# A change to a kernel

A Trainium2 kernel in raw Bass. Each change is traced through the code before it is run; then its result is given, and at the end why.

## The kernel

This version passes the check below. Parts that the changes do not touch are left out, as marked.

~~~python
from contextlib import ExitStack
import concourse.bass as bass
import numpy as np
from concourse import mybir
F32 = mybir.dt.float32
F32R = mybir.dt.float32r
U32 = mybir.dt.uint32
ALU = mybir.AluOpType
ACT = mybir.ActivationFunctionType
P = 128
EPS = 1e-5
TWO_PI_HI = 6.28125
TWO_PI_LO = float(np.float32(2 * np.pi - 6.28125))
INV_TWO_PI = float(np.float32(1 / (2 * np.pi)))
ROUND = float(1.5 * 2**23)
PI_BELOW = 3.1415925
def lrpe_block_kernel(nc, x, w_qkvu_t, b_qkvu, w_out_t, b_out, theta, ln_w, ln_b,
                      w_r_t, w_k_t, w_v_t, mu_r, mu_k, consts, out):
    B, N, D = x.shape
    C = D // P
    BLK = 512
    T = BLK // P
    NP = N // BLK
    NT = N // P
    G = 64
    SMALL_LOADS = 8
    assert B == 2 and D == 2 * P and T == 4
    x_v = x.rearrange("b (p t i) c -> b p i t c", t=T, i=P)
    out_v = out.rearrange("b (p t i) c -> b p i t c", t=T, i=P)
    with ExitStack() as ctx:
        def sb(name, shape, dt=F32, stack=None):
            return (stack or ctx).enter_context(nc.sbuf_tensor(name, shape, dt))
        def sem(name):
            return ctx.enter_context(nc.semaphore(name))
        xn_t = sb("xn_t", [P, C, B, 1 + N])
        q_t = sb("q_t", [P, C, B, N])
        rot_t = sb("rot_t", [P, 2, C, N])
        mix_hi = sb("mix_hi", [P, 4, C, D], F32R)
        mix_lo = sb("mix_lo", [P, 4, C, D], F32R)
        const = sb("const", [P, P + G + NT])
        cols = sb("cols", [P, 6 * C])
        neg_half = sb("neg_half", [P, T])
        neg_one = sb("neg_one", [P, T])
        eps = sb("eps", [P, T])
        half_pi = sb("half_pi", [P, 1])
        tick = sb("tick", [P, 1])
        stats = sb("stats", [P, T, 6])
        mv = sb("mv", [P, 2, T, 2])
        rstd = sb("rstd", [P, 2, T])
        nmr = sb("nmr", [P, 2, T])
        ident, mask, pos = const[:, 0:P], const[:, P:P + G], const[:, P + G:P + G + NT]
        bq, bu, lnw, lnb, mur, muk = (cols[:, C * i:C * i + C] for i in range(6))
        one = ExitStack()
# ... lines 54 to 56 left out
        w_lo = sb("w_lo", [P, C, 4 * D], F32R, stack=one)
        xn_hi = sb("xn_hi", [P, B, C, BLK], F32R, stack=one)
        xn_lo = sb("xn_lo", [P, B, C, BLK], F32R, stack=one)
        x_in = sb("x_in", [P, B, T, D], stack=one)
# ... lines 61 to 63 left out
        v_sb = sb("v_sb", [P, T, D], stack=one)
        u_out = sb("u_out", [P, B, C, BLK], stack=one)
        theta_bc = sb("theta_bc", [P, D], stack=one)
        b_v_bc = sb("b_v_bc", [P, D], stack=one)
        b_row = sb("b_row", [P, D], F32R, stack=one)
        ones_r = sb("ones_r", [P, P], F32R, stack=one)
        kv_acc = sb("kv_acc", [P, B, C, 2, G], stack=one)
        one.close()
        w_raw = w_stage[:].rearrange("p (c n) -> p c n", c=C)
        mix_raw = w_stage[:].rearrange("p (w c n) -> p w c n", w=4, c=C)
        b_raw = q_t[0:1, 0, 0, 0:D]
        two = ExitStack()
        kv_bd = sb("kv_bd", [P, B, 2, C, P], stack=two)
        q_rot = sb("q_rot", [P, 2, C, BLK], stack=two)
        diff = sb("diff", [P, C, BLK], stack=two)
        x_mix = sb("x_mix", [P, C, BLK], stack=two)
        xk_hi = sb("xk_hi", [P, C, BLK], F32R, stack=two)
        xk_lo = sb("xk_lo", [P, C, BLK], F32R, stack=two)
        xr_hi = sb("xr_hi", [P, C, BLK], F32R, stack=two)
        xr_lo = sb("xr_lo", [P, C, BLK], F32R, stack=two)
        k_relu = sb("k_relu", [P, BLK], stack=two)
        k_sq = sb("k_sq", [P, BLK], stack=two)
        ka_hi = sb("ka_hi", [P, C, BLK], F32R, stack=two)
        ka_lo = sb("ka_lo", [P, C, BLK], F32R, stack=two)
        z = sb("z", [P, T, D], stack=two)
        z_aff = sb("z_aff", [P, C, BLK], stack=two)
        u_in = sb("u_in", [P, C, BLK], stack=two)
        gated = sb("gated", [P, C, BLK], stack=two)
        g_hi = sb("g_hi", [P, C, BLK], F32R, stack=two)
        g_lo = sb("g_lo", [P, C, BLK], F32R, stack=two)
        r_tanh = sb("r_tanh", [P, T, D], stack=two)
        y = sb("y", [P, B, T, D], stack=two)
        x_res = sb("x_res", [P, B, T, D], stack=two)
        b_out_bc = sb("b_out_bc", [P, D], stack=two)
        two.close()
        u_dram = nc.dram_tensor("u_dram", [B, C, P, N], F32, kind="Internal").ap()
        bank = [ctx.enter_context(nc.psum_tensor(f"bank{i}", [P, BLK], F32)) for i in range(4)]
        pair_a = ctx.enter_context(nc.psum_tensor("pair_a", [P, 2, BLK], F32))
        pair_b = ctx.enter_context(nc.psum_tensor("pair_b", [P, 2, BLK], F32))
        k_ps, v_ps, rot_ps, kv_ps = bank
        xn_ps, qu_ps = pair_a, pair_b
        o_ps, z_ps = pair_a, pair_b
        kf_ps = bank[0]
        vf_ps = bank[1], bank[2]
        r_ps = bank[2], z_ps[:, 0]
        w_ps = bank[3], z_ps[:, 1]
        x_loaded = [sem(f"x_loaded{b}") for b in range(B)]
        w_loaded = [sem("w_kv_loaded"), sem("w_qu_loaded")]
# ... lines 112 to 114 left out
        bout_loaded = sem("bout_loaded")
# ... lines 116 to 121 left out
        mix_halved, mix_hi_ready, mix_lo_ready = sem("mix_halved"), sem("mix_hi_ready"), sem("mix_lo_ready")
        b_row_ready = sem("b_row_ready")
        u_spilled = [sem(f"u_spilled{b}") for b in range(B)]
        mv_ready, rstd_ready = sem("mv_ready"), sem("rstd_ready")
        xn_ready = sem("xn_ready")
        xn_transposed = sem("xn_transposed")
        xn_t_ready = sem("xn_t_ready")
# ... lines 129 to 131 left out
        q_proj, u_proj = sem("q_proj"), sem("u_proj")
        q_ready, u_ready = sem("q_ready"), sem("u_ready")
        k_rot_ready = sem("k_rot_ready")
        kv_done, kv_added = sem("kv_done"), sem("kv_added")
        rot_ready = sem("rot_ready")
        rot_transposed, rot_t_ready = sem("rot_transposed"), sem("rot_t_ready")
        kv_bd_zeroed = sem("kv_bd_zeroed")
        kv_turned, kv_bd_ready = sem("kv_turned"), sem("kv_bd_ready")
# ... lines 140 to 153 left out
        vf_done, rv_ready = sem("vf_done"), sem("rv_ready")
# ... lines 155 to 158 left out
        block = ctx.enter_context(nc.Block())
        def turns(eng, body):
            body(0, False)
            with eng.Fori(1, NP - 1) as p:
                body(p, False)
            body(NP - 1, True)
        def wait_for(eng, semaphore, count):
            if not (isinstance(count, int) and count <= 0):
                eng.wait_ge(semaphore, count)
        def unit(p, b):
            return 2 * p + b
        def next_unit(p, b):
            return (p, 1) if b == 0 else (p + 1, 0)
        def unit_before(p, b):
            return (p, 0) if b == 1 else (p - 1, 1)
        def has_before(p, b):
            return not (isinstance(p, int) and p == 0 and b == 0)
        def tokens(p, shift=0):
            return bass.ds(p * BLK + shift, BLK)
        @block.sync
        def _(sp):
            sp.dma_start(x_in[:, 0], x_v[0, 0]).then_inc(x_loaded[0], 16)
            w_v = w_qkvu_t.rearrange("(c p) n -> p c n", p=P)
            sp.dma_start(w_raw[:, :, 0:2 * D], w_v[:, :, 0:2 * D]).then_inc(w_loaded[0], 16)
            sp.dma_start(x_in[:, 1], x_v[1, 0]).then_inc(x_loaded[1], 16)
            sp.dma_start(w_raw[:, :, 2 * D:], w_v[:, :, 2 * D:]).then_inc(w_loaded[1], 16)
            sp.wait_ge(w_hi_ready, 2)
            sp.wait_ge(w_lo_ready, 2)
            for i, w in enumerate((w_r_t, w_k_t, w_v_t, w_out_t)):
                sp.dma_start(mix_raw[:, i], w.rearrange("(c p) n -> p c n", p=P)).then_inc(mix_loaded, 16)
            def phase1(p, last):
                for b in range(B):
                    u = unit(p, b)
                    if not last:
                        sp.wait_ge(xn_transposed, u + 1)
                        sp.dma_start(x_in[:, b], x_v[b, bass.ds(p + 1, 1)].rearrange("o i t c -> i (o t) c")
                                     ).then_inc(x_loaded[b], 16)
                    sp.wait_ge(u_ready, 2 * u + 2)
                    sp.dma_start(u_dram[b, :, :, tokens(p)].rearrange("c p n -> p c n"), u_out[:, b]
                                 ).then_inc(u_spilled[b], 16)
            turns(sp, phase1)
            for b in range(B):
                sp.wait_ge(u_spilled[b], 16 * NP)
            sp.wait_ge(kv_turned, B)
            sp.dma_start(b_out_bc[:], b_out.to_broadcast([P, D])).then_inc(bout_loaded, 16)
            def store(p, b, u):
                sp.wait_ge(y_ready, 2 * u + 2)
                sp.dma_start(out_v[b, bass.ds(p, 1)].rearrange("o i t c -> i (o t) c"), y[:, b]
                             ).then_inc(stored[b], 16)
            def phase2(p, last):
                for b in range(B):
                    u = unit(p, b)
                    wait_for(sp, y_part, 2 * (u - 1))
                    sp.dma_start(x_res[:, b], x_v[b, bass.ds(p, 1)].rearrange("o i t c -> i (o t) c")
                                 ).then_inc(res_loaded[b], 16)
                    wait_for(sp, gated_ready, 2 * u)
                    sp.dma_start(u_in[:], u_dram[b, :, :, tokens(p)].rearrange("c p n -> p c n")
                                 ).then_inc(u_loaded, 16)
                    if has_before(p, b):
                        store(*unit_before(p, b), u - 1)
            turns(sp, phase2)
            store(NP - 1, B - 1, B * NP - 1)
            for b in range(B):
                sp.wait_ge(stored[b], 16 * NP)
        @block.gpsimd
        def _(pool):
            nc.gpsimd.memset(neg_half[:], -0.5).then_inc(pool_step, 1)
            nc.gpsimd.memset(kv_acc[:], 0.0).then_inc(zeroed, 1)
            nc.gpsimd.memset(xn_t[:, :, :, 0:1], 0.0).then_inc(zeroed, 1)
            nc.gpsimd.memset(neg_one[:], -1.0).then_inc(pool_step, 1)
            nc.gpsimd.memset(eps[:], EPS).then_inc(pool_step, 1)
            pool.wait_ge(pool_step, 3)
            def rstd_of(b, ready, base):
                nc.gpsimd.tensor_tensor(rstd[:, b], mv[:, b, :, 1], eps[:], ALU.add).then_inc(pool_step, 1)
                nc.gpsimd.tensor_tensor(nmr[:, b], mv[:, b, :, 0], neg_one[:], ALU.mult).then_inc(pool_step, 1)
                pool.wait_ge(pool_step, base + 2)
                nc.gpsimd.tensor_tensor(rstd[:, b], rstd[:, b], neg_half[:], ALU.pow).then_inc(pool_step, 1)
                pool.wait_ge(pool_step, base + 3)
                nc.gpsimd.tensor_tensor(nmr[:, b], nmr[:, b], rstd[:, b], ALU.mult).then_inc(ready, 1)
            def phase1(p, last):
                for b in range(B):
                    u = unit(p, b)
                    pool.wait_ge(mv_ready, u + 1)
                    rstd_of(b, rstd_ready, 3 + 3 * u)
                    if isinstance(p, int) and p == 0:
                        half = slice(b * 2 * D, (b + 1) * 2 * D)
                        pool.wait_ge(w_hi_ready, b + 1)
                        nc.gpsimd.tensor_tensor(w_lo[:, :, half], w_raw[:, :, half], w_hi[:, :, half].bitcast(F32),
                                                ALU.subtract).then_inc(w_lo_ready, 1)
            turns(pool, phase1)
            pool.wait_ge(mix_hi_ready, 1)
            nc.gpsimd.tensor_tensor(mix_lo[:], mix_raw, mix_hi[:].bitcast(F32), ALU.subtract).then_inc(mix_lo_ready, 1)
            pool.wait_ge(rot_ready, 2 * NP)
            nc.gpsimd.memset(kv_bd[:], 0.0).then_inc(kv_bd_zeroed, 1)
            pool.wait_ge(mix_lo_ready, 1)
            pool.wait_ge(kv_added, B * NP)
            pool.wait_ge(xn_t_ready, B * NP)
            def make_diff(p, b, u):
                wait_for(pool, xr_raw_ready, u)
                nc.gpsimd.tensor_tensor(diff[:], xn_t[:, :, b, tokens(p, 1)], xn_t[:, :, b, tokens(p)],
                                        ALU.subtract).then_inc(diff_ready, 1)
            def xr_low(u):
                pool.wait_ge(xr_raw_ready, u + 1)
                pool.wait_ge(xr_split, 2 * u + 1)
                nc.gpsimd.tensor_tensor(xr_lo[:], x_mix[:], xr_hi[:].bitcast(F32), ALU.subtract).then_inc(xr_split, 1)
            make_diff(0, 0, 0)
            xr_low(0)
            pool.wait_ge(bout_loaded, 16)
            def add_residual(b, u, j):
                pool.wait_ge(xb_ready, u + 1)
                pool.wait_ge(rv_ready, 2 * u + j + 1)
                nc.gpsimd.tensor_tensor(y[:, b, 2 * j:2 * j + 2], y[:, b, 2 * j:2 * j + 2],
                                        x_res[:, b, 2 * j:2 * j + 2], ALU.add).then_inc(y_part, 1)
            def phase2(p, last):
                for b in range(B):
                    u = unit(p, b)
                    end = last and b == 1
                    if not end:
                        make_diff(*next_unit(p, b), u + 1)
                    if has_before(p, b):
                        add_residual(1 - b, u - 1, 1)
                    pool.wait_ge(mv2_ready, u + 1)
                    rstd_of(b, rstd2_ready, 3 + 3 * B * NP + 3 * u)
                    pool.wait_ge(res_loaded[b], 16 * (p + 1))
                    nc.gpsimd.tensor_tensor(x_res[:, b], x_res[:, b], b_out_bc[:].unsqueeze(1).to_broadcast([P, T, D]),
                                            ALU.add).then_inc(xb_ready, 1)
                    if not end:
                        xr_low(u + 1)
                    add_residual(b, u, 0)
            turns(pool, phase2)
            add_residual(B - 1, B * NP - 1, 1)
        @block.scalar
        def _(act):
            act.dma_start(const[:], consts).then_inc(consts_loaded, 16)
            act.dma_start(theta_bc[:], theta.to_broadcast([P, D])).then_inc(consts_loaded, 16)
            nc.scalar.preload_act_table_set("silu_and_others")
            act.dma_start(b_raw, b_qkvu[:, 0:D]).then_inc(small_loaded, 16)
            act.dma_start(b_v_bc[:], b_qkvu[:, D:2 * D].to_broadcast([P, D])).then_inc(small_loaded, 16)
            col = lambda a: a.rearrange("o (c p) -> p (o c)", p=P)
            with nc.allow_non_contiguous_dma(reason="six columns of a few hundred bytes"):
                for dst, src in ((bq, col(b_qkvu[:, 2 * D:3 * D])), (bu, col(b_qkvu[:, 3 * D:4 * D])),
                                 (lnw, col(ln_w)), (lnb, col(ln_b)), (mur, col(mu_r)), (muk, col(mu_k))):
                    act.dma_start(dst, src).then_inc(small_loaded, 16)
            def keep_xn_t(p, b, u):
                act.wait_ge(xn_transposed, u + 1)
                nc.scalar.activation(xn_t[:, :, b, tokens(p, 1)], xn_ps[:], ACT.Copy).then_inc(xn_t_ready, 1)
            def sin_cos(n):
                act.wait_ge(angle_step, 7 * (n + 1))
                nc.scalar.activation(rot[:, 1], angle[:, 0], ACT.Sin).then_inc(rot_ready, 1)
                nc.scalar.activation(rot[:, 0], angle[:, 1], ACT.Sin, bias=half_pi[:], scale=-1.0).then_inc(rot_ready, 1)
            def keep_rot_t(p, j, count):
                act.wait_ge(rot_transposed, count + 1)
                nc.scalar.activation(rot_t[:, j // C, j % C, tokens(p)], rot_ps[:], ACT.Copy).then_inc(rot_t_ready, 1)
            for i in range(2):
                act.wait_ge(w_loaded[i], 16)
# ... lines 314 to 319 left out
            act.wait_ge(b_row_ready, 1)
            def phase1(p, last):
                for b in range(B):
                    u = unit(p, b)
                    for j in range(2):
                        act.wait_ge(k_proj, 2 * u + j + 1)
                        if j == 0:
                            wait_for(act, k_rot_ready, 2 * u)
                        nc.scalar.activation(k_silu[:, 2 * j:2 * j + 2], k_ps[:].rearrange("p (t n) -> p t n", t=2),
                                             ACT.Silu).then_inc(k_silu_ready, 1)
# ... lines 330 to 334 left out
                    for c in range(C):
                        act.wait_ge(q_proj, 2 * u + c + 1)
                        nc.scalar.activation(q_t[:, c, b, tokens(p)], qu_ps[:, c], ACT.Silu, bias=bq[:, c:c + 1]
                                             ).then_inc(q_ready, 1)
                    for c in range(C):
                        act.wait_ge(u_proj, 2 * u + c + 1)
                        wait_for(act, u_spilled[b], 16 * p)
                        nc.scalar.activation(u_out[:, b, c], qu_ps[:, c], ACT.Identity, bias=bu[:, c:c + 1]
                                             ).then_inc(u_ready, 1)
                    keep_rot_t(p, 2 * b + 1, 4 * p + 2 * b + 1)
                    if last and b == 0:
# ... lines 346 to 349 left out
                if not last:
                    act.wait_ge(k_rot_ready, 2 * unit(p, 1) + 2)
                    sin_cos(p + 1)
            turns(act, phase1)
            def split_xr(u):
                act.wait_ge(xr_raw_ready, u + 1)
                wait_for(act, r_done, 2 * u)
                nc.scalar.activation(xr_hi[:], x_mix[:], ACT.Copy).then_inc(xr_split, 1)
            def split_xk(u):
                act.wait_ge(xk_raw_ready, u + 1)
                wait_for(act, kf_done, 2 * u)
                nc.scalar.activation(xk_hi[:], x_mix[:], ACT.Copy).then_inc(xk_split, 1)
            def gate(u, j):
                act.wait_ge(r_done, 2 * u + j + 1)
                wait_for(act, rv_ready, 2 * u)
                nc.scalar.activation(r_tanh[:, 2 * j:2 * j + 2], r_ps[j][:].rearrange("p (t n) -> p t n", t=2),
                                     ACT.Tanh, scale=0.5).then_inc(tanh_ready, 1)
            def split_gated(u):
                for c in range(C):
                    act.wait_ge(gated_ready, 2 * u + c + 1)
                    wait_for(act, w_done, 2 * u)
                    nc.scalar.activation(g_hi[:, c], gated[:, c], ACT.Copy).then_inc(g_hi_ready, 1)
            def phase2(p, last):
                for b in range(B):
                    u = unit(p, b)
                    end = last and b == 1
                    for c in range(C):
                        act.wait_ge(kf_done, 2 * u + c + 1)
                        wait_for(act, ka_hi_ready, 2 * u + c)
                        nc.scalar.activation(k_relu[:], kf_ps[:], ACT.Relu).then_inc(relu_done, 1)
                        act.wait_ge(relu_done, 2 * u + c + 1)
                        wait_for(act, ka_lo_ready, 2 * u + c)
                        nc.scalar.activation(k_sq[:], k_relu[:], ACT.Square).then_inc(k_sq_ready, 1)
                        wait_for(act, vf_done, 2 * u)
                        nc.scalar.activation(ka_hi[:, c], k_relu[:], ACT.Square).then_inc(ka_hi_ready, 1)
                        if c == 0 and has_before(p, b):
                            split_gated(u - 1)
                    gate(u, 0)
                    if not end:
                        split_xk(u + 1)
                    act.wait_ge(rstd2_ready, u + 1)
                    wait_for(act, z_transposed, u)
                    for t in range(T):
                        ins = nc.scalar.activation(z[:, t], o_ps[:, t // 2, (t % 2) * D:(t % 2 + 1) * D], ACT.Identity,
                                                   bias=nmr[:, b, t:t + 1], scale=rstd[:, b, t:t + 1])
                    ins.then_inc(z_ready, 1)
                    gate(u, 1)
                    if not end:
                        split_xr(u + 1)
                    for c in range(C):
                        act.wait_ge(z_transposed, u + 1)
                        wait_for(act, gated_ready, 2 * u)
                        nc.scalar.activation(z_aff[:, c], z_ps[:, c], ACT.Identity, bias=lnb[:, c:c + 1],
                                             scale=lnw[:, c:c + 1]).then_inc(aff_ready, 1)
            act.wait_ge(kv_added, B * NP)
            split_xk(0)
            split_xr(0)
            turns(act, phase2)
            split_gated(B * NP - 1)
        @block.vector
        def _(dve):
            count = [0]
            def then(ins):
                count[0] += 1
                ins.then_inc(dve_step, 1)
                dve.wait_ge(dve_step, count[0])
# ... lines 416 to 418 left out
            def stats1(p, b, u):
                dve.wait_ge(x_loaded[b], 16 * (p + 1))
                for t in range(T):
                    nc.vector.bn_stats(stats[:, t], x_in[:, b, t]).then_inc(stats_ready, 1)
                dve.wait_ge(stats_ready, T * (u + 1))
                nc.vector.memset(tick[:], 0.0)
                for t in range(T):
                    ins = nc.vector.bn_aggr(mv[:, b, t], stats[:, t])
                ins.then_inc(mv_ready, 1)
            def norm1(b, u):
                dve.wait_ge(rstd_ready, u + 1)
                for t in range(T):
                    ins = nc.vector.tensor_scalar(x_in[:, b, t], x_in[:, b, t], mv[:, b, t, 0:1], rstd[:, b, t:t + 1],
                                                  ALU.subtract, ALU.mult)
                ins.then_inc(xn_ready, 1)
            def split(p, b, u):
                dve.wait_ge(xn_t_ready, u + 1)
                wait_for(dve, u_proj, 2 * (u - 1))
                nc.vector.tensor_copy(xn_hi[:, b], xn_t[:, :, b, tokens(p, 1)]).then_inc(split_ready, 1)
                dve.wait_ge(split_ready, 2 * u + 1)
                nc.vector.tensor_tensor(xn_lo[:, b], xn_t[:, :, b, tokens(p, 1)], xn_hi[:, b].bitcast(F32),
                                        ALU.subtract).then_inc(split_ready, 1)
            ANGLE_STEPS = 7
            def angles(n, first, end):
                a, k = angle[:, 0], angle[:, 1]
                steps = (
                    lambda: nc.vector.tensor_tensor(a, theta_bc[:].unsqueeze(1).to_broadcast([P, T, D]),
                                                    pos[:, bass.ds(n * T, T)].unsqueeze(2).to_broadcast([P, T, D]),
                                                    ALU.mult),
                    lambda: nc.vector.tensor_scalar(k, a, INV_TWO_PI, ROUND, ALU.mult, ALU.add),
                    lambda: nc.vector.tensor_scalar(k, k, -ROUND, None, ALU.add),
                    lambda: nc.vector.scalar_tensor_tensor(a, k, -TWO_PI_HI, a, ALU.mult, ALU.add),
                    lambda: nc.vector.scalar_tensor_tensor(a, k, -TWO_PI_LO, a, ALU.mult, ALU.add),
                    lambda: nc.vector.tensor_scalar(a, a, PI_BELOW, -PI_BELOW, ALU.min, ALU.max),
                    lambda: nc.vector.tensor_scalar(k.bitcast(U32), a.bitcast(U32), 0x7FFFFFFF, None, ALU.bitwise_and),
                )
                assert len(steps) == ANGLE_STEPS
                for i in range(first, end):
                    if i == 0:
                        wait_for(dve, rot_ready, 2 * n)
                    else:
                        dve.wait_ge(angle_step, ANGLE_STEPS * n + i)
                    steps[i]().then_inc(angle_step, 1)
            def rotate_k(u, j, b):
                dve.wait_ge(k_silu_ready, 2 * u + j + 1)
                if j == 0:
                    wait_for(dve, kv_done, u)
                for cs in range(2):
                    ins = nc.vector.tensor_tensor(k_rot[:, 2 * j:2 * j + 2, cs], k_silu[:, 2 * j:2 * j + 2],
                                                  rot[:, cs, 2 * j:2 * j + 2], ALU.mult)
                ins.then_inc(k_rot_ready, 1)
            def add_kv(b, u):
                dve.wait_ge(kv_done, u + 1)
                nc.vector.tensor_tensor(kv_acc[:, b], kv_acc[:, b],
                                        kv_ps[:, 0:C * 2 * G].rearrange("p (c s g) -> p c s g", c=C, s=2),
                                        ALU.add).then_inc(kv_added, 1)
            def add_bias_v(u, j):
                dve.wait_ge(v_proj, 2 * u + j + 1)
                wait_for(dve, kv_done, u)
                nc.vector.tensor_tensor(v_sb[:, 2 * j:2 * j + 2], v_ps[:].rearrange("p (t n) -> p t n", t=2),
                                        b_v_bc[:].unsqueeze(1).to_broadcast([P, 2, D]), ALU.add).then_inc(v_ready, 1)
            dve.wait_ge(consts_loaded, 32)
            angles(0, 0, 3)
# ... lines 482 to 492 left out
            def phase1(p, last):
                for b in range(B):
# ... lines 495 to 498 left out
                    for j in range(2):
                        if b == 0 and j == 0:
                            if isinstance(p, int) and p == 0:
                                add_bias_v(u, 0)
                                add_bias_v(u, 1)
                            dve.wait_ge(rot_ready, 2 * p + 2)
                        rotate_k(u, j, b)
                        if not (isinstance(p, int) and u == 0):
                            add_bias_v(u, j)
                    if not end:
                        split(*next_unit(p, b), u + 1)
                    if not last:
                        stats1(p + 1, b, u + 2)
                        angles(p + 1, *((0, 4) if b == 0 else (4, ANGLE_STEPS)))
                    add_kv(b, u)
            turns(dve, phase1)
            dve.wait_ge(kv_bd_zeroed, 1)
            for b in range(B):
                dve.wait_ge(kv_turned, b + 1)
                turned = bank[b][:, 0:C * P].rearrange("p (c e) -> p c e", c=C)
                for cs in range(2):
                    for h in range(2):
                        rows, src, e = slice(G * h, G * h + G), slice(G * cs, G * cs + G), slice(G * h, G * h + G)
                        ins = nc.vector.tensor_tensor(kv_bd[rows, b, cs, :, e], turned[src, :, e],
                                                      mask[src].unsqueeze(1).to_broadcast([G, C, G]), ALU.mult)
                ins.then_inc(kv_bd_ready, 1)
            def rotate_q(p, b, u, *parts):
                wait_for(dve, o_done, 2 * u)
                for cs in parts:
                    nc.vector.tensor_tensor(q_rot[:, cs], q_t[:, :, b, tokens(p)], rot_t[:, cs, :, tokens(p)],
                                            ALU.mult).then_inc(q_rot_ready, 1)
            def mixed(mu, p, b, u, ready):
                dve.wait_ge(diff_ready, u + 1)
                for c in range(C):
                    ins = nc.vector.scalar_tensor_tensor(x_mix[:, c], diff[:, c], mu[:, c:c + 1],
                                                         xn_t[:, c, b, tokens(p)], ALU.mult, ALU.add)
                ins.then_inc(ready, 1)
            def xk_raw(p, b, u):
                wait_for(dve, xr_split, 2 * u)
                mixed(muk, p, b, u, xk_raw_ready)
            def xk_low(u):
                dve.wait_ge(xk_split, 2 * u + 1)
                nc.vector.tensor_tensor(xk_lo[:], x_mix[:], xk_hi[:].bitcast(F32), ALU.subtract).then_inc(xk_split, 1)
            def xr_raw(p, b, u):
                dve.wait_ge(xk_split, 2 * u + 2)
                mixed(mur, p, b, u, xr_raw_ready)
            def ka_low(u, c):
                dve.wait_ge(k_sq_ready, 2 * u + c + 1)
                dve.wait_ge(ka_hi_ready, 2 * u + c + 1)
                nc.vector.tensor_tensor(ka_lo[:, c], k_sq[:], ka_hi[:, c].bitcast(F32), ALU.subtract
                                        ).then_inc(ka_lo_ready, 1)
            def gated_low(u):
                dve.wait_ge(g_hi_ready, 2 * u + 2)
                nc.vector.tensor_tensor(g_lo[:], gated[:], g_hi[:].bitcast(F32), ALU.subtract).then_inc(g_lo_ready, 1)
            def finish(p, b, u, j):
                dve.wait_ge(w_done, 2 * u + j + 1)
                dve.wait_ge(y_part, 2 * u + j + 1)
                nc.vector.tensor_tensor(y[:, b, 2 * j:2 * j + 2], w_ps[j][:].rearrange("p (t n) -> p t n", t=2),
                                        y[:, b, 2 * j:2 * j + 2], ALU.add).then_inc(y_ready, 1)
            dve.wait_ge(q_ready, 2 * B * NP)
            dve.wait_ge(u_ready, 2 * B * NP)
            dve.wait_ge(rot_t_ready, 4 * NP)
            xk_raw(0, 0, 0)
            rotate_q(0, 0, 0, 0, 1)
            xk_low(0)
            xr_raw(0, 0, 0)
            def phase2(p, last):
                for b in range(B):
                    u = unit(p, b)
                    end = last and b == 1
                    def gate_v(j):
                        dve.wait_ge(vf_done, 2 * u + j + 1)
                        dve.wait_ge(tanh_ready, 2 * u + j + 1)
                        if j == 0:
                            wait_for(dve, stored[b], 16 * p)
                        nc.vector.scalar_tensor_tensor(y[:, b, 2 * j:2 * j + 2], r_tanh[:, 2 * j:2 * j + 2], 1.0,
                                                       vf_ps[j][:].rearrange("p (t n) -> p t n", t=2),
                                                       ALU.add, ALU.mult).then_inc(rv_ready, 1)
                    for j in range(2):
                        if j == 0:
                            ka_low(u, 0)
                        dve.wait_ge(o_done, 2 * u + j + 1)
                        for i in range(2):
                            nc.vector.bn_stats(stats[:, 2 * j + i], o_ps[:, j, i * D:(i + 1) * D]).then_inc(stats_ready, 1)
                        if j == 0 and has_before(p, b):
                            gated_low(u - 1)
                    dve.wait_ge(stats_ready, T * (B * NP + u + 1))
                    nc.vector.memset(tick[:], 0.0)
                    for t in range(T):
                        ins = nc.vector.bn_aggr(mv[:, b, t], stats[:, t])
                    ins.then_inc(mv2_ready, 1)
                    ka_low(u, 1)
                    if not end:
                        xk_raw(*next_unit(p, b), u + 1)
                        rotate_q(*next_unit(p, b), u + 1, 0)
                    if has_before(p, b):
                        finish(*unit_before(p, b), u - 1, 0)
                    if not end:
                        xk_low(u + 1)
                    if has_before(p, b):
                        finish(*unit_before(p, b), u - 1, 1)
                    if not end:
                        xr_raw(*next_unit(p, b), u + 1)
                        rotate_q(*next_unit(p, b), u + 1, 1)
                    gate_v(0)
                    gate_v(1)
                    for c in range(C):
                        dve.wait_ge(aff_ready, 2 * u + c + 1)
                        if c == 0:
                            dve.wait_ge(u_loaded, 16 * (u + 1))
                            wait_for(dve, g_lo_ready, u)
                        nc.vector.tensor_tensor(gated[:, c], z_aff[:, c], u_in[:, c], ALU.mult).then_inc(gated_ready, 1)
# ... lines 611 to 615 left out
        def _(pe):
            K0, V0, Q0, U0 = 0, D, 2 * D, 3 * D
            def turn_xn(b, u):
                pe.wait_ge(xn_ready, u + 1)
                wait_for(pe, xn_t_ready, u)
                for c in range(C):
                    for t in range(T):
                        ins = nc.tensor.transpose(xn_ps[:, c, t * P:(t + 1) * P], x_in[:, b, t, c * P:(c + 1) * P], ident)
                ins.then_inc(xn_transposed, 1)
            def tile_pair(ps, b, j, w0, bias):
                if bias:
                    nc.tensor.matmul(ps[:], ones_r[:], b_row[:].unsqueeze(1).to_broadcast([P, 2, D]),
                                     start=True, stop=False)
                for i in range(2):
                    t = 2 * j + i
                    for c in range(C):
                        for x_part, w_part in ((xn_hi, w_hi), (xn_hi, w_lo), (xn_lo, w_hi)):
                            ins = nc.tensor.matmul(ps[:, i * D:(i + 1) * D], x_part[:, b, c, t * P:(t + 1) * P],
                                                   w_part[:, c, w0:w0 + D],
                                                   start=not bias and c == 0 and x_part is xn_hi and w_part is w_hi,
                                                   stop=(i == 1 or not bias) and c == C - 1 and x_part is xn_lo)
                return ins
            def channels(ps, b, w0):
                for c in range(C):
                    for w_part, x_part in ((w_hi, xn_hi), (w_lo, xn_hi), (w_hi, xn_lo)):
                        ins = nc.tensor.matmul(ps, w_part[:, c, w0:w0 + P], x_part[:, b, c],
                                               start=c == 0 and w_part is w_hi and x_part is xn_hi,
                                               stop=c == C - 1 and x_part is xn_lo)
                return ins
            def turn_rot(j, count):
                wait_for(pe, rot_t_ready, count)
                for t in range(T):
                    ins = nc.tensor.transpose(rot_ps[:, t * P:(t + 1) * P],
                                              rot[:, j // C, t, (j % C) * P:(j % C + 1) * P], ident)
                ins.then_inc(rot_transposed, 1)
            pe.wait_ge(consts_loaded, 32)
            turn_xn(0, 0)
            pe.wait_ge(zeroed, 4)
            pe.wait_ge(w_hi_ready, 1)
            pe.wait_ge(w_lo_ready, 1)
            pe.wait_ge(b_row_ready, 1)
            def phase1(p, last):
                for b in range(B):
                    u = unit(p, b)
                    pe.wait_ge(split_ready, 2 * u + 2)
                    for j in range(2):
                        wait_for(pe, k_silu_ready, 2 * u + j)
                        tile_pair(k_ps, b, j, K0, True).then_inc(k_proj, 1)
                        wait_for(pe, v_ready, 2 * u + j)
                        tile_pair(v_ps, b, j, V0, False).then_inc(v_proj, 1)
                    if not (last and b == 1):
                        turn_xn(next_unit(p, b)[1], u + 1)
                    if b == 0:
                        pe.wait_ge(rot_ready, 2 * p + 2)
                    turn_rot(2 * b, 4 * p + 2 * b)
                    pe.wait_ge(w_hi_ready, 2)
                    pe.wait_ge(w_lo_ready, 2)
                    for c in range(C):
                        wait_for(pe, u_ready, 2 * u)
                        channels(qu_ps[:, c], b, Q0 + c * P).then_inc(q_proj, 1)
                    for c in range(C):
                        pe.wait_ge(q_ready, 2 * u + c + 1)
                        channels(qu_ps[:, c], b, U0 + c * P).then_inc(u_proj, 1)
                    turn_rot(2 * b + 1, 4 * p + 2 * b + 1)
                    pe.wait_ge(v_ready, 2 * u + 2)
                    pe.wait_ge(k_rot_ready, 2 * u + 2)
                    wait_for(pe, kv_added, u)
                    for t in range(T):
                        for c in range(C):
                            for h in range(2):
                                d0 = c * P + h * G
                                ins = nc.tensor.matmul(
                                    kv_ps[h * G:(h + 1) * G, c * 2 * G:(c + 1) * 2 * G],
                                    v_sb[:, t, d0:d0 + G], k_rot[:, t, :, d0:d0 + G],
                                    start=t == 0 and c == 0, stop=t == T - 1, skip_group_check=True)
                    ins.then_inc(kv_done, 1)
            turns(pe, phase1)
            for b in range(B):
                pe.wait_ge(kv_added, B * NP)
                for c in range(C):
                    ins = nc.tensor.transpose(bank[b][:, c * P:(c + 1) * P],
                                              kv_acc[:, b, c].rearrange("p s g -> p (s g)"), ident)
                ins.then_inc(kv_turned, 1)
            W_R, W_K, W_V, W_O = range(4)
            def rows(ps, x_hi, x_lo, w, j):
                for i in range(2):
                    t = 2 * j + i
                    for c in range(C):
                        for x_part, w_part in ((x_hi, mix_hi), (x_hi, mix_lo), (x_lo, mix_hi)):
                            ins = nc.tensor.matmul(ps[:, i * D:(i + 1) * D], x_part[:, c, t * P:(t + 1) * P],
                                                   w_part[:, w, c],
                                                   start=c == 0 and x_part is x_hi and w_part is mix_hi,
                                                   stop=c == C - 1 and x_part is x_lo)
                return ins
            pe.wait_ge(mix_hi_ready, 1)
            pe.wait_ge(mix_lo_ready, 1)
            def project(u, j):
                pe.wait_ge(g_hi_ready, 2 * u + 2)
                pe.wait_ge(g_lo_ready, u + 1)
                wait_for(pe, y_ready, 2 * u)
                rows(w_ps[j], g_hi, g_lo, W_O, j).then_inc(w_done, 1)
            def phase2(p, last):
                for b in range(B):
                    u = unit(p, b)
                    def attend(j):
                        for i in range(2):
                            t = 2 * j + i
                            for c in range(C):
                                for cs in range(2):
                                    ins = nc.tensor.matmul(o_ps[:, j, i * D + c * P:i * D + (c + 1) * P],
                                                           q_rot[:, cs, c, t * P:(t + 1) * P], kv_bd[:, b, cs, c],
                                                           start=cs == 0, stop=cs == 1)
                        ins.then_inc(o_done, 1)
                    def mix_k(o):
                        wait_for(pe, relu_done, 2 * u + o)
                        for c in range(C):
                            for w_part, x_part in ((mix_hi, xk_hi), (mix_lo, xk_hi), (mix_hi, xk_lo)):
                                ins = nc.tensor.matmul(kf_ps[:], w_part[:, W_K, c, o * P:(o + 1) * P], x_part[:, c],
                                                       start=c == 0 and w_part is mix_hi and x_part is xk_hi,
                                                       stop=c == C - 1 and x_part is xk_lo)
                        ins.then_inc(kf_done, 1)
                    def mix_r(j):
                        wait_for(pe, rv_ready, 2 * u)
                        if j == 1:
                            wait_for(pe, aff_ready, 2 * u)
                        rows(r_ps[j], xr_hi, xr_lo, W_R, j).then_inc(r_done, 1)
                    def mix_v(j):
                        if j == 0:
                            wait_for(pe, rv_ready, 2 * u)
                        else:
                            pe.wait_ge(tanh_ready, 2 * u + 1)
                        rows(vf_ps[j], ka_hi, ka_lo, W_V, j).then_inc(vf_done, 1)
                    pe.wait_ge(xk_split, 2 * u + 2)
                    mix_k(0)
                    if isinstance(p, int) and p == 0 and b == 0:
                        pe.wait_ge(kv_bd_ready, B)
                    pe.wait_ge(q_rot_ready, 2 * u + 2)
                    wait_for(pe, z_ready, u)
                    attend(0)
                    mix_k(1)
                    attend(1)
                    pe.wait_ge(xr_split, 2 * u + 2)
                    for j in range(2):
                        mix_r(j)
                        if has_before(p, b):
                            project(u - 1, j)
                    pe.wait_ge(ka_hi_ready, 2 * u + 2)
                    pe.wait_ge(ka_lo_ready, 2 * u + 2)
                    mix_v(0)
                    mix_v(1)
                    pe.wait_ge(z_ready, u + 1)
                    for c in range(C):
                        if c == 0:
                            pe.wait_ge(tanh_ready, 2 * u + 2)
                        else:
                            wait_for(pe, y_ready, 2 * u)
                        for t in range(T):
                            ins = nc.tensor.transpose(z_ps[:, c, t * P:(t + 1) * P], z[:, t, c * P:(c + 1) * P], ident)
                    ins.then_inc(z_transposed, 1)
# ... lines 775 to 777 left out
def kernel(L0_attn_x, L0_attn_context, L0_attn_Wqkvu, L0_attn_bqkvu, L0_attn_Wout, L0_attn_bout, L0_attn_theta,
# ... lines 779 to 809 left out
    args = [nc.dram_tensor(n, a.shape, mybir.dt.from_np(a.dtype), kind="ExternalInput").ap() for n, a in arrays.items()]
    out = nc.dram_tensor("out", x.shape, mybir.dt.from_np(x.dtype), kind="ExternalOutput").ap()
# ... lines 812 to 815 left out
~~~

## The check

Each version is built for the chip and then run in the instruction-level simulator with its race detector on. The run must end, and the outputs must be finite and agree with the reference within bounds. A version can fail by a data race, a semaphore race, a deadlock, NaN or inf, wrong values, a read of memory that it has not written, or a refusal by the build. The simulator fills memory that was never written with NaN and refuses most reads of bytes that still belong to an earlier tile. The race detector takes semaphore waits and drains, with what follows from them, as order. Queue order serves between TensorE's matmuls and transposes, except in the row-tile case below; on another engine it does not order a compute instruction's write after an earlier compute instruction's read, whatever the distance. It also counts as data races, when nothing orders them, two engines on one PSUM bank and 32-partition quadrant, reads included; two matmuls from different row tiles of one tiling mode into one bank and quadrant; and two Pool instructions in which different Q7 cores both read or both write the same 16 partitions, the cores being counted from each operand's start partition. A wait on an engine's compute instruction covers its earlier compute instructions. Most reads of SBUF or PSUM bytes last written under another tensor's name are refused, padding included.

## Change 1, to the kernel above

~~~diff
--- before.py
+++ after.py
@@ -39,6 +39,7 @@
         mix_lo = sb("mix_lo", [P, 4, C, D], F32R)
         const = sb("const", [P, P + G + NT])
         cols = sb("cols", [P, 6 * C])
+        b_out_bc = sb("b_out_bc", [P, D])
         neg_half = sb("neg_half", [P, T])
         neg_one = sb("neg_one", [P, T])
         eps = sb("eps", [P, T])
@@ -74,27 +75,26 @@
         b_raw = q_t[0:1, 0, 0, 0:D]
         two = ExitStack()
         kv_bd = sb("kv_bd", [P, B, 2, C, P], stack=two)
-        q_rot = sb("q_rot", [P, 2, C, BLK], stack=two)
         diff = sb("diff", [P, C, BLK], stack=two)
         x_mix = sb("x_mix", [P, C, BLK], stack=two)
         xk_hi = sb("xk_hi", [P, C, BLK], F32R, stack=two)
         xk_lo = sb("xk_lo", [P, C, BLK], F32R, stack=two)
         xr_hi = sb("xr_hi", [P, C, BLK], F32R, stack=two)
+        q_rot = sb("q_rot", [P, 2, C, BLK], stack=two)
         xr_lo = sb("xr_lo", [P, C, BLK], F32R, stack=two)
         k_relu = sb("k_relu", [P, BLK], stack=two)
         k_sq = sb("k_sq", [P, BLK], stack=two)
         ka_hi = sb("ka_hi", [P, C, BLK], F32R, stack=two)
         ka_lo = sb("ka_lo", [P, C, BLK], F32R, stack=two)
+        x_res = sb("x_res", [P, B, T, D], stack=two)
         z = sb("z", [P, T, D], stack=two)
         z_aff = sb("z_aff", [P, C, BLK], stack=two)
         u_in = sb("u_in", [P, C, BLK], stack=two)
         gated = sb("gated", [P, C, BLK], stack=two)
+        r_tanh = sb("r_tanh", [P, T, D], stack=two)
         g_hi = sb("g_hi", [P, C, BLK], F32R, stack=two)
         g_lo = sb("g_lo", [P, C, BLK], F32R, stack=two)
-        r_tanh = sb("r_tanh", [P, T, D], stack=two)
         y = sb("y", [P, B, T, D], stack=two)
-        x_res = sb("x_res", [P, B, T, D], stack=two)
-        b_out_bc = sb("b_out_bc", [P, D], stack=two)
         two.close()
         u_dram = nc.dram_tensor("u_dram", [B, C, P, N], F32, kind="Internal").ap()
         bank = [ctx.enter_context(nc.psum_tensor(f"bank{i}", [P, BLK], F32)) for i in range(4)]
@@ -197,10 +197,7 @@
                     sp.dma_start(u_dram[b, :, :, tokens(p)].rearrange("c p n -> p c n"), u_out[:, b]
                                  ).then_inc(u_spilled[b], 16)
             turns(sp, phase1)
-            for b in range(B):
-                sp.wait_ge(u_spilled[b], 16 * NP)
-            sp.wait_ge(kv_turned, B)
-            sp.dma_start(b_out_bc[:], b_out.to_broadcast([P, D])).then_inc(bout_loaded, 16)
+            sp.wait_ge(xn_transposed, B * NP)
             def store(p, b, u):
                 sp.wait_ge(y_ready, 2 * u + 2)
                 sp.dma_start(out_v[b, bass.ds(p, 1)].rearrange("o i t c -> i (o t) c"), y[:, b]
@@ -211,6 +208,9 @@
                     wait_for(sp, y_part, 2 * (u - 1))
                     sp.dma_start(x_res[:, b], x_v[b, bass.ds(p, 1)].rearrange("o i t c -> i (o t) c")
                                  ).then_inc(res_loaded[b], 16)
+                    if isinstance(p, int) and p == 0:
+                        sp.wait_ge(u_spilled[b], 16 * NP)
+                        sp.wait_ge(k_rot_ready, 2 * B * NP)
                     wait_for(sp, gated_ready, 2 * u)
                     sp.dma_start(u_in[:], u_dram[b, :, :, tokens(p)].rearrange("c p n -> p c n")
                                  ).then_inc(u_loaded, 16)
@@ -246,12 +246,10 @@
                         nc.gpsimd.tensor_tensor(w_lo[:, :, half], w_raw[:, :, half], w_hi[:, :, half].bitcast(F32),
                                                 ALU.subtract).then_inc(w_lo_ready, 1)
             turns(pool, phase1)
+            pool.wait_ge(rot_ready, 2 * NP)
+            nc.gpsimd.memset(kv_bd[:], 0.0).then_inc(kv_bd_zeroed, 1)
             pool.wait_ge(mix_hi_ready, 1)
             nc.gpsimd.tensor_tensor(mix_lo[:], mix_raw, mix_hi[:].bitcast(F32), ALU.subtract).then_inc(mix_lo_ready, 1)
-            pool.wait_ge(rot_ready, 2 * NP)
-            nc.gpsimd.memset(kv_bd[:], 0.0).then_inc(kv_bd_zeroed, 1)
-            pool.wait_ge(mix_lo_ready, 1)
-            pool.wait_ge(kv_added, B * NP)
             pool.wait_ge(xn_t_ready, B * NP)
             def make_diff(p, b, u):
                 wait_for(pool, xr_raw_ready, u)
@@ -299,6 +297,7 @@
                 for dst, src in ((bq, col(b_qkvu[:, 2 * D:3 * D])), (bu, col(b_qkvu[:, 3 * D:4 * D])),
                                  (lnw, col(ln_w)), (lnb, col(ln_b)), (mur, col(mu_r)), (muk, col(mu_k))):
                     act.dma_start(dst, src).then_inc(small_loaded, 16)
+            act.dma_start(b_out_bc[:], b_out.to_broadcast([P, D])).then_inc(bout_loaded, 16)
             def keep_xn_t(p, b, u):
                 act.wait_ge(xn_transposed, u + 1)
                 nc.scalar.activation(xn_t[:, :, b, tokens(p, 1)], xn_ps[:], ACT.Copy).then_inc(xn_t_ready, 1)
@@ -401,7 +400,6 @@
                         wait_for(act, gated_ready, 2 * u)
                         nc.scalar.activation(z_aff[:, c], z_ps[:, c], ACT.Identity, bias=lnb[:, c:c + 1],
                                              scale=lnw[:, c:c + 1]).then_inc(aff_ready, 1)
-            act.wait_ge(kv_added, B * NP)
             split_xk(0)
             split_xr(0)
             turns(act, phase2)
@@ -510,12 +508,18 @@
                     if not last:
                         stats1(p + 1, b, u + 2)
                         angles(p + 1, *((0, 4) if b == 0 else (4, ANGLE_STEPS)))
+                    if end:
+                        dve.wait_ge(kv_bd_zeroed, 1)
+                        block_diagonal(0, xn_ps[:, 0])
+                        xk_raw(0, 0, 0)
+                        dve.wait_ge(u_proj, 2 * B * NP)
+                        dve.wait_ge(rot_t_ready, 4 * (NP - 1))
+                        rotate_q(0, 0, 0, 0, 1)
+                        xk_low(0)
                     add_kv(b, u)
-            turns(dve, phase1)
-            dve.wait_ge(kv_bd_zeroed, 1)
-            for b in range(B):
+            def block_diagonal(b, turned):
                 dve.wait_ge(kv_turned, b + 1)
-                turned = bank[b][:, 0:C * P].rearrange("p (c e) -> p c e", c=C)
+                turned = turned[:, 0:C * P].rearrange("p (c e) -> p c e", c=C)
                 for cs in range(2):
                     for h in range(2):
                         rows, src, e = slice(G * h, G * h + G), slice(G * cs, G * cs + G), slice(G * h, G * h + G)
@@ -555,12 +559,7 @@
                 dve.wait_ge(y_part, 2 * u + j + 1)
                 nc.vector.tensor_tensor(y[:, b, 2 * j:2 * j + 2], w_ps[j][:].rearrange("p (t n) -> p t n", t=2),
                                         y[:, b, 2 * j:2 * j + 2], ALU.add).then_inc(y_ready, 1)
-            dve.wait_ge(q_ready, 2 * B * NP)
-            dve.wait_ge(u_ready, 2 * B * NP)
-            dve.wait_ge(rot_t_ready, 4 * NP)
-            xk_raw(0, 0, 0)
-            rotate_q(0, 0, 0, 0, 1)
-            xk_low(0)
+            turns(dve, phase1)
             xr_raw(0, 0, 0)
             def phase2(p, last):
                 for b in range(B):
@@ -569,6 +568,9 @@
                     def gate_v(j):
                         dve.wait_ge(vf_done, 2 * u + j + 1)
                         dve.wait_ge(tanh_ready, 2 * u + j + 1)
+                        if isinstance(p, int) and u == 0 and j == 0:
+                            for spilled in u_spilled:
+                                dve.wait_ge(spilled, 16 * NP)
                         if j == 0:
                             wait_for(dve, stored[b], 16 * p)
                         nc.vector.scalar_tensor_tensor(y[:, b, 2 * j:2 * j + 2], r_tanh[:, 2 * j:2 * j + 2], 1.0,
@@ -588,6 +590,9 @@
                         ins = nc.vector.bn_aggr(mv[:, b, t], stats[:, t])
                     ins.then_inc(mv2_ready, 1)
                     ka_low(u, 1)
+                    if isinstance(p, int) and p == 0 and b == 0:
+                        dve.wait_ge(rot_t_ready, 4 * NP)
+                        block_diagonal(1, w_ps[0])
                     if not end:
                         xk_raw(*next_unit(p, b), u + 1)
                         rotate_q(*next_unit(p, b), u + 1, 0)
@@ -642,6 +647,12 @@
                                                start=c == 0 and w_part is w_hi and x_part is xn_hi,
                                                stop=c == C - 1 and x_part is xn_lo)
                 return ins
+            def turn_kv(b, ps):
+                pe.wait_ge(kv_added, 2 * NP - 1 + b)
+                for c in range(C):
+                    ins = nc.tensor.transpose(ps[:, c * P:(c + 1) * P],
+                                              kv_acc[:, b, c].rearrange("p s g -> p (s g)"), ident)
+                ins.then_inc(kv_turned, 1)
             def turn_rot(j, count):
                 wait_for(pe, rot_t_ready, count)
                 for t in range(T):
@@ -665,6 +676,9 @@
                         tile_pair(v_ps, b, j, V0, False).then_inc(v_proj, 1)
                     if not (last and b == 1):
                         turn_xn(next_unit(p, b)[1], u + 1)
+                    else:
+                        pe.wait_ge(xn_t_ready, B * NP)
+                        turn_kv(0, xn_ps[:, 0])
                     if b == 0:
                         pe.wait_ge(rot_ready, 2 * p + 2)
                     turn_rot(2 * b, 4 * p + 2 * b)
@@ -690,12 +704,6 @@
                                     start=t == 0 and c == 0, stop=t == T - 1, skip_group_check=True)
                     ins.then_inc(kv_done, 1)
             turns(pe, phase1)
-            for b in range(B):
-                pe.wait_ge(kv_added, B * NP)
-                for c in range(C):
-                    ins = nc.tensor.transpose(bank[b][:, c * P:(c + 1) * P],
-                                              kv_acc[:, b, c].rearrange("p s g -> p (s g)"), ident)
-                ins.then_inc(kv_turned, 1)
             W_R, W_K, W_V, W_O = range(4)
             def rows(ps, x_hi, x_lo, w, j):
                 for i in range(2):
@@ -747,13 +755,15 @@
                         rows(vf_ps[j], ka_hi, ka_lo, W_V, j).then_inc(vf_done, 1)
                     pe.wait_ge(xk_split, 2 * u + 2)
                     mix_k(0)
-                    if isinstance(p, int) and p == 0 and b == 0:
-                        pe.wait_ge(kv_bd_ready, B)
+                    if isinstance(p, int) and p == 0:
+                        pe.wait_ge(kv_bd_ready, b + 1)
                     pe.wait_ge(q_rot_ready, 2 * u + 2)
                     wait_for(pe, z_ready, u)
                     attend(0)
                     mix_k(1)
                     attend(1)
+                    if isinstance(p, int) and p == 0 and b == 0:
+                        turn_kv(1, w_ps[0])
                     pe.wait_ge(xr_split, 2 * u + 2)
                     for j in range(2):
                         mix_r(j)
~~~

### Trace

1. Hunks, in order.
 - `b_out_bc` becomes persistent (1024 bytes).
 - Stack `two` is reordered: `q_rot` after `xr_hi`, `x_res` after `ka_lo`, `r_tanh` before `g_hi`.
 - SP: the `b_out_bc` DMA and the `u_spilled`/`kv_turned` waits go; `xn_transposed` B*NP comes in; for p == 0, `u_spilled[b]` and `k_rot_ready` guard `u_in`.
 - Pool: `kv_bd` memset goes before `mix_lo`; waits on `mix_lo_ready` and `kv_added` go.
 - ACT: loads `b_out_bc`; loses its `kv_added` wait.
 - DVE: in the last phase-1 unit, `block_diagonal(0)`, `xk_raw`, `rotate_q`, `xk_low` precede the last `add_kv`; `turns` moves down; `gate_v` gains spill waits; `block_diagonal(1, w_ps[0])` goes into unit 0.
 - PE: `turn_kv(0, xn_ps[:, 0])` in the last unit, `turn_kv(1, w_ps[0])` after `attend(1)` of unit 0; `kv_bd_ready` becomes b + 1.

2. Layout. The allocations of `angle`, `w_stage`, `w_hi`, `rot`, `k_silu`, `k_rot` are left out: six names, six lines. The waits fit `angle` 0-8, `w_stage` 8-16, `w_hi` 16-24 (KiB); this is inferred. Printed sizes then give `w_lo` 24-32, `xn_hi` 32-40, `xn_lo` 40-48, `x_in` 48-56. `rot` 56-64, `k_silu` 64-68, `k_rot` 68-76 are inferred. Then `v_sb` 76-80, `u_out` 80-88, `theta_bc` 88, `b_v_bc` 89, `b_row` 90, `ones_r` 91-91.5, `kv_acc` 91.5-93.5.
 New `two`: `kv_bd` 0-4, `diff` 4-8, `x_mix` 8-12, `xk_hi` 12-16, `xk_lo` 16-20, `xr_hi` 20-24, `q_rot` 24-32, `xr_lo` 32-36, `k_relu`/`k_sq` 36-40, `ka_hi`/`ka_lo` 40-48, `x_res` 48-56, `z` 56-60, `z_aff` 60-64, `u_in` 64-68, `gated` 68-72, `r_tanh` 72-76, `g_hi` 76-80, `g_lo` 80-84, `y` 84-92.

3. Space. N is not printed. For N = 2048: `xn_t` 32784, `q_t` 32768, `rot_t` 32768, mix 16384, `const` 832, `cols` 48, small tensors 280, `b_out_bc` 1024 make 116888. Stack `one` is 95744. The sum is 212632, against 208 KiB = 212992 (the Trainium skill's SBUF page gives about 208 KiB usable). Rounding each tensor to 32 bytes adds 136: 212768, still inside. Smaller N is easy. The padding rule is not printed, so a little doubt stays.

4. `kv_bd` and `diff` over `angle`. Pool waits `rot_ready` 2*NP, met by ACT's last `sin_cos`, which reads both halves. The DVE accesses are chained by `angle_step`. The zero column of `xn_t` precedes the third `pool_step` increment, which Pool waits for. Both hold.

5. `x_mix` and `xk_hi` over `w_stage`: is `mix_raw` still being read? Pool issues `mix_lo` before `make_diff`; DVE's `dve.wait_ge(diff_ready, u + 1)` covers earlier Pool instructions. ACT's `mix_hi` read is covered through `mix_hi_ready`. ACT writes `xk_hi` after `xk_raw_ready`. Ordered.

6. `q_rot` over `w_lo`, `xk_lo` over `w_hi`. DVE waits `u_proj` 2*B*NP = 4*NP, the last reads of both weights and of `xn_hi`/`xn_lo`. Is `q_t` written? PE's last U channels waited `q_ready` 2u+2 = 4*NP, so yes. For `rot_t`, unit 0 reads tokens 0..511, covered by the first four increments; 4*(NP-1) suffices as `turns` makes NP at least 2. Unit 1 uses the same tokens. The 4*NP wait in unit 0 precedes unit 2's rotation. `xr_hi` and `xr_lo` follow `xr_raw_ready`.

7. `x_res` over `x_in`: `xn_transposed` B*NP covers every PE read, and PE waited `xn_ready`, behind the DVE statistics and normalisation. `u_in` over `k_silu`: `k_rot_ready` 4*NP covers the readers. `u_spilled[b]` 16*NP makes the DRAM data landed before it is loaded.

8. `z`, `z_aff`, `gated`, `r_tanh`, `g_hi` over `rot`, `k_rot`, `v_sb`: the first writes follow `rstd2_ready`, `aff_ready`, `r_done` or `gated_ready`, all downstream of phase-2 PE work, hence of `turn_rot` and the kv matmuls. `g_lo` and `y` over `u_out`: `gate_v` in unit 0 waits both spill semaphores, before either write on DVE.

9. Does `y[:, 1]` (88-92) destroy live data? It covers 0.5 KiB of `kv_acc[:, 0]`, read by `turn_kv(0)` and waited through `kv_turned`. `kv_acc[:, 1]` is 92.5-93.5 and untouched. `ones_r` and `b_row` are read by phase-1 PE work; `theta_bc` and `b_v_bc` reads reach DVE again through `angle_step` to ACT and `v_ready` to PE to `kv_done`. That closes the same-engine write-after-read too.

10. First transpose. At u = 2NP-1 PE waits `xn_t_ready` B*NP, so ACT has read `pair_a`. `kv_added` 2NP-1 comes at the end of unit 2NP-2, batch 0's final sum. DVE reads pair_a bank 0 after `kv_turned` 1; `attend(0)` overwrites it only after `kv_bd_ready` 1. No bank conflict.

11. Second transpose into bank 3. DVE's last `add_kv` reads that bank; PE waits `kv_added` 2NP. DVE reads after `kv_turned` 2. The next writer is `project(0, 0)` in unit 1, behind `g_lo_ready` 1, which DVE issues later than `block_diagonal(1)`. Unit 1's `attend` waits `kv_bd_ready` 2. DVE writes `kv_bd` batch 1 after `kv_turned` 2, behind PE's reads of batch 0 in unit 0, and on disjoint bytes.

12. Deadlock in the last unit? DVE has issued both `rotate_k` and `add_bias_v` parts, so PE passes `tile_pair` and transposes. `diff_ready` needs Pool's `mix_hi_ready`; its ACT producer lies partly in omitted lines under `last and b == 0`, so that part is not traced. `u_proj` 4*NP needs PE, ACT and SP spills only. `xk_low` waits `xk_split` 1: ACT finishes its last unit through `keep_rot_t`, whose transpose PE issues before the kv matmuls, and no longer waits `kv_added`. Had that wait stayed, a cycle would exist; it is gone. PE's kv matmuls need `kv_added` 2NP-1, already reached, so `add_kv` then finishes.

13. Deadlock in unit 0? PE runs `mix_k(0)` after `xk_split` 2, `attend(0)`, `mix_k(1)`, `attend(1)`, `turn_kv(1)`. DVE's `ka_low(0, 1)` needs only `mix_k(1)` through ACT, then `kv_turned` 2. No cycle. `mix_k(0)` reuses bank 0 after `k_rot_ready`, which follows ACT's Silu reads. `mix_r(0)` reuses bank 2 after `xr_split`, later than ACT's last `keep_rot_t`.

14. `b_out_bc` is written by an ACT-issued DMA under its own name into private bytes; Pool still waits `bout_loaded` 16. The helper functions are defined before the moved `turns(dve, phase1)` call. Slices `xn_ps[:, 0]` and `w_ps[0]` are both [P, BLK], legal for the transposes and rearranges.

15. No fault follows from the printed lines. The riskiest new access is DVE's write of `x_mix` over `w_stage` inside phase 1; it is closed by `dve.wait_ge(diff_ready, u + 1)` behind Pool's `mix_lo`. The residual doubt is the omitted allocations and padding. The forecast is a pass.

Verdict before the run: it passes the check (chance of passing: 86 in 100).

### Result

The version passed the check.

## Why change 1 passed

A near version failed with a data race:

~~~text
RaceCondition: Single-core race (core 0)
WRITE(y) without proper synchronization with prior op READ(u_out) that updates u_spilled1 to 64, but this WRITE only waited on u_spilled1 >= 48. The prior op is SDMA packets on HWDGE queue of SP (qSPDynamicHW) engines 0,1,2,3,4,5,6,7,8,9,10,11,12,13,14,15 (#21 on engine 0).
Prior Instruction I-120 :  SP DMACopy wait:S[u_ready]>=16 out=[dt.float32@u_dram_set+525824:[[2048, 128], [262144, 2], [1, 512]]] in=[dt.float32@u_out_set+1024:[[2048, 128], [512, 2], [1, 512]]] queue=qSPDynamicHW mode=Copy oob_is_err=True cce_op=AluOpType.bypass single_packet=False ant_dge_precooked=True  update:S[u_spilled1]+=16
[cut]
~~~

From that version to this one:

~~~diff
--- before.py
+++ after.py
@@ -569,6 +569,7 @@
                         dve.wait_ge(vf_done, 2 * u + j + 1)
                         dve.wait_ge(tanh_ready, 2 * u + j + 1)
-                        if isinstance(p, int) and p == 0 and j == 0:
-                            dve.wait_ge(u_spilled[b], 16 * NP)
+                        if isinstance(p, int) and u == 0 and j == 0:
+                            for spilled in u_spilled:
+                                dve.wait_ge(spilled, 16 * NP)
                         if j == 0:
                             wait_for(dve, stored[b], 16 * p)
~~~

The easiest place to break is `gate_v` in unit 0, the first write of `y`. On the inferred offsets `u_out` is at 80-88 KiB and the reordered `y` at 84-92, so `y[:, 0]` covers `u_out[:, 1]`: batch 0 of the new tensor lies over batch 1 of the old one. The change also removes SP's wait on both spills before `b_out_bc`.

The line that holds is `for spilled in u_spilled:` with `dve.wait_ge(spilled, 16 * NP)`. The near version waited only on `u_spilled[b]`, so its first write waited on `u_spilled0`. Its message names WRITE(y) against READ(u_out), with source `u_out_set+1024`. One batch is C*BLK = 1024 elements, so this is batch 1. The read is the last spill: `S[u_ready]>=16` is 2*7+2, unit 7, so NP = 4 and the full count is 64. The 48 already known is likely ACT's `wait_for(act, u_spilled[b], 16 * p)` at p = 3.

The deciding rule is the Trainium skill's DMA page: only the full completion count says that the whole transfer is done. The message applies it, 64 against 48. `g_lo`, at 80-84 over `u_out[:, 0]`, is first written in unit 1, after both waits.

On a chip. No chip run of this version is shown, and a pass in the simulator leaves that open.

The trace in hindsight. The forecast was right. Step 8 decided it: it put `g_lo` and `y` over `u_out` and closed both with the two spill waits in `gate_v` of unit 0. It did not spell out that `y[:, 0]` crosses onto batch 1, though step 2's offsets give this. Step 3's sum recounts to 116888 + 95744 = 212632, or 212768 with padding; its assumed N = 2048 fits NP = 4 in the near run, and the pass settles that the build finds room. Step 2's offsets for the omitted allocations were inferred, and step 12 left the `mix_hi` producer untraced; the pass shows that the run ends and no race is reported, not the exact offsets.

To carry over. When scratch tensors are reordered over a buffer that DMAs still read, recompute which batch slice covers which. Wait for the full count of each semaphore whose DMA reads the covered bytes, not the one with the writer's own batch index.
